# Bounds on the number of DMAs outstanding in the token scatter, the expert-result gather and the final output store

A Trainium2 kernel in raw Bass, reviewed for correctness before it was run.

## The reference

~~~python
import numpy as np
import jax
import jax.numpy as jnp
def _softmax(x, axis=-1):
    return jax.nn.softmax(x, axis=axis)
def _gelu(x):
    return jax.nn.gelu(x, approximate=True)
def _silu(x):
    return jax.nn.silu(x)
def _sigmoid(x):
    return jax.nn.sigmoid(x)
def _layernorm(x, axis=-1, eps=1e-05):
    m = jnp.mean(x, axis=axis, keepdims=True)
    v = jnp.var(x, axis=axis, keepdims=True)
    return (x - m) / jnp.sqrt(v + eps)
def _scatter_add(tgt, idx, src, axis=0):
    return tgt.at[idx].add(src)
def _segment_sum(src, seg, n):
    return jax.ops.segment_sum(src, seg, n)
kernel_name = 'mk_xattn_ffn_d1_seqx_r8_fab4b9'
def setup_inputs(seed: int=0):
    np.random.seed(seed)
    _w = jnp.asarray
    def _rec_inputs():
        import jax
        import jax.numpy as jnp
        _rk = jax.random.key(seed)
        x = -0.000125 + 0.9999 * jax.random.normal(jax.random.fold_in(_rk, 1), (32, 64, 512), jnp.float32)
        _lenS = 64 - jax.random.randint(jax.random.fold_in(_rk, 7), (32,), 0, max(1, 64 // 4) + 1, jnp.int32)
        _lenS2 = 64 - jax.random.randint(jax.random.fold_in(_rk, 8), (32,), 0, max(1, 64 // 4) + 1, jnp.int32)
        _ctx_4096P = jax.random.normal(jax.random.fold_in(_rk, 11), (32, 16, 512), jnp.float32)
        _ctx_4096c = jax.random.dirichlet(jax.random.fold_in(_rk, 511), 0.3 * jnp.ones((16,), jnp.float32), (32, 64))
        _ctx_4096t = jnp.einsum('bsk,bkd->bsd', _ctx_4096c, _ctx_4096P)
        _ctx_4096t = _ctx_4096t * jax.lax.rsqrt(jnp.mean(jnp.square(_ctx_4096t)) + 1e-12) * 0.953939
        ctx_4096 = -1.52775e-05 + 0.999936 * (_ctx_4096t + 0.3 * jax.random.normal(jax.random.fold_in(_rk, 611), (32, 64, 512), jnp.float32))
        return (x, ctx_4096)
    x, ctx_4096 = _rec_inputs()
    def _L0_xattn_setup():
        import jax, jax.numpy as jnp
        import numpy as np
        H = 8
        C = 2
        def _autocorrelation(Q, K, V):
            B, L, D = Q.shape
            d = D // H
            q = Q.reshape(B, L, H, d).transpose(0, 2, 1, 3)
            k = K.reshape(B, L, H, d).transpose(0, 2, 1, 3)
            v = V.reshape(B, L, H, d).transpose(0, 2, 1, 3)
            qf = jnp.fft.fft(q, axis=2)
            kf = jnp.fft.fft(k, axis=2)
            corr = jnp.fft.ifft(qf * jnp.conj(kf), axis=2).real
            topk = int(C * np.log(L))
            w, idx = jax.lax.top_k(corr.transpose(0, 1, 3, 2), topk)
            w = jax.nn.softmax(w, axis=-1)
            pos = jnp.arange(L)[:, None]
            out = jnp.zeros_like(v)
            for i in range(topk):
                g = jnp.minimum(idx[:, :, None, :, i] + pos, L - 1)
                out = out + w[:, :, None, :, i] * jnp.take_along_axis(v, g, axis=2)
            return out.transpose(0, 2, 1, 3).reshape(B, L, D)
        key = jax.random.key(seed)
        k1, k2, k3 = jax.random.split(key, 3)
        B, L, D = (16, 64, 512)
        Q = jax.random.normal(k1, (B, L, D), dtype=jnp.float32)
        K = jax.random.normal(k2, (B, L, D), dtype=jnp.float32)
        V = jax.random.normal(k3, (B, L, D), dtype=jnp.float32)
        return {'Q': Q, 'K': K, 'V': V}
    _L0_xattn_all = _L0_xattn_setup()
    _L0_xattn_in = {k: v for k, v in _L0_xattn_all.items() if k in ()}
    del _L0_xattn_all
    def _L0_ffn_setup():
        import jax, jax.numpy as jnp
        import numpy as np
        HIDDEN = 512
        MOE_INTER = 128
        SHARED_INTER = 512
        NUM_EXPERTS = 16
        TOP_K = 2
        def _moe_forward(x, gate_w, w_gate_up, w_down, shared_w_gate_up, shared_w_down):
            orig_shape = x.shape
            x2 = x.reshape(-1, orig_shape[-1])
            gu_s = x2 @ shared_w_gate_up.T
            g_s, u_s = jnp.split(gu_s, 2, axis=-1)
            shared_out = jax.nn.silu(g_s) * u_s @ shared_w_down.T
            logits = x2 @ gate_w.T
            probs = jax.nn.softmax(logits, axis=-1)
            topk_vals, topk_idx = jax.lax.top_k(probs, TOP_K)
            topk_vals = topk_vals / jnp.sum(topk_vals, axis=-1, keepdims=True)
            combine = jnp.sum(jax.nn.one_hot(topk_idx, NUM_EXPERTS, dtype=x2.dtype) * topk_vals[..., None], axis=1)
            gu = jnp.einsum('th,eih->eti', x2, w_gate_up)
            g, u = jnp.split(gu, 2, axis=-1)
            act = jax.nn.silu(g) * u
            out_e = jnp.einsum('eti,ehi->eth', act, w_down)
            moe_out = jnp.einsum('eth,te->th', out_e, combine)
            return (moe_out + shared_out).reshape(orig_shape)
        key = jax.random.key(seed)
        ks = jax.random.split(key, 6)
        s = 0.02
        hidden_states = jax.random.normal(ks[0], (2, 256, HIDDEN), dtype=jnp.float32)
        gate_w = jax.random.normal(ks[1], (NUM_EXPERTS, HIDDEN), dtype=jnp.float32) * s
        w_gate_up = jax.random.normal(ks[2], (NUM_EXPERTS, 2 * MOE_INTER, HIDDEN), dtype=jnp.float32) * s
        w_down = jax.random.normal(ks[3], (NUM_EXPERTS, HIDDEN, MOE_INTER), dtype=jnp.float32) * s
        shared_w_gate_up = jax.random.normal(ks[4], (2 * SHARED_INTER, HIDDEN), dtype=jnp.float32) * s
        shared_w_down = jax.random.normal(ks[5], (HIDDEN, SHARED_INTER), dtype=jnp.float32) * s
        return {'hidden_states': hidden_states, 'gate_w': gate_w, 'w_gate_up': w_gate_up, 'w_down': w_down, 'shared_w_gate_up': shared_w_gate_up, 'shared_w_down': shared_w_down}
    _L0_ffn_all = _L0_ffn_setup()
    _L0_ffn_in = {k: v for k, v in _L0_ffn_all.items() if k in ('gate_w', 'w_gate_up', 'w_down', 'shared_w_gate_up', 'shared_w_down')}
    del _L0_ffn_all
    return {'x': x, 'ctx_4096': ctx_4096, 'L0_ffn_gate_w': _L0_ffn_in['gate_w'], 'L0_ffn_w_gate_up': _L0_ffn_in['w_gate_up'], 'L0_ffn_w_down': _L0_ffn_in['w_down'], 'L0_ffn_shared_w_gate_up': _L0_ffn_in['shared_w_gate_up'], 'L0_ffn_shared_w_down': _L0_ffn_in['shared_w_down']}
def reference(x, ctx_4096, L0_ffn_gate_w, L0_ffn_w_gate_up, L0_ffn_w_down, L0_ffn_shared_w_gate_up, L0_ffn_shared_w_down):
    import jax
    import jax.numpy as jnp
    def _L0_xattn_ref(Q, K, V):
        import jax, jax.numpy as jnp
        import numpy as np
        H = 8
        C = 2
        def _autocorrelation(Q, K, V):
            B, L, D = Q.shape
            d = D // H
            q = Q.reshape(B, L, H, d).transpose(0, 2, 1, 3)
            k = K.reshape(B, L, H, d).transpose(0, 2, 1, 3)
            v = V.reshape(B, L, H, d).transpose(0, 2, 1, 3)
            qf = jnp.fft.fft(q, axis=2)
            kf = jnp.fft.fft(k, axis=2)
            corr = jnp.fft.ifft(qf * jnp.conj(kf), axis=2).real
            topk = int(C * np.log(L))
            w, idx = jax.lax.top_k(corr.transpose(0, 1, 3, 2), topk)
            w = jax.nn.softmax(w, axis=-1)
            pos = jnp.arange(L)[:, None]
            out = jnp.zeros_like(v)
            for i in range(topk):
                g = jnp.minimum(idx[:, :, None, :, i] + pos, L - 1)
                out = out + w[:, :, None, :, i] * jnp.take_along_axis(v, g, axis=2)
            return out.transpose(0, 2, 1, 3).reshape(B, L, D)
        return _autocorrelation(Q, K, V)
    def _L0_ffn_ref(hidden_states, gate_w, w_gate_up, w_down, shared_w_gate_up, shared_w_down):
        import jax, jax.numpy as jnp
        import numpy as np
        HIDDEN = 512
        MOE_INTER = 128
        SHARED_INTER = 512
        NUM_EXPERTS = 16
        TOP_K = 2
        def _moe_forward(x, gate_w, w_gate_up, w_down, shared_w_gate_up, shared_w_down):
            orig_shape = x.shape
            x2 = x.reshape(-1, orig_shape[-1])
            gu_s = x2 @ shared_w_gate_up.T
            g_s, u_s = jnp.split(gu_s, 2, axis=-1)
            shared_out = jax.nn.silu(g_s) * u_s @ shared_w_down.T
            logits = x2 @ gate_w.T
            probs = jax.nn.softmax(logits, axis=-1)
            topk_vals, topk_idx = jax.lax.top_k(probs, TOP_K)
            topk_vals = topk_vals / jnp.sum(topk_vals, axis=-1, keepdims=True)
            combine = jnp.sum(jax.nn.one_hot(topk_idx, NUM_EXPERTS, dtype=x2.dtype) * topk_vals[..., None], axis=1)
            gu = jnp.einsum('th,eih->eti', x2, w_gate_up)
            g, u = jnp.split(gu, 2, axis=-1)
            act = jax.nn.silu(g) * u
            out_e = jnp.einsum('eti,ehi->eth', act, w_down)
            moe_out = jnp.einsum('eth,te->th', out_e, combine)
            return (moe_out + shared_out).reshape(orig_shape)
        return _moe_forward(hidden_states, gate_w, w_gate_up, w_down, shared_w_gate_up, shared_w_down)
    x = x + _L0_xattn_ref(_layernorm(x, axis=-1), ctx_4096, ctx_4096)
    x = x + _L0_ffn_ref(_layernorm(x, axis=-1), L0_ffn_gate_w, L0_ffn_w_gate_up, L0_ffn_w_down, L0_ffn_shared_w_gate_up, L0_ffn_shared_w_down)
    return x
_drawn_inputs = setup_inputs
def setup_inputs(seed=0):
    import zlib
    import numpy as np
    out = dict(_drawn_inputs(seed))
    spreads = {}
    factors = {'L0_ffn_gate_w': 4.719,
     'L0_ffn_w_gate_up': 4.378,
     'L0_ffn_w_down': 4.408,
     'L0_ffn_shared_w_gate_up': 2.816,
     'L0_ffn_shared_w_down': 2.808}
    for name, (base, spread) in spreads.items():
        noise = np.random.default_rng([zlib.crc32(name.encode()), seed]).standard_normal(out[name].shape)
        drawn = base * np.exp(spread * noise) if base else spread * noise
        out[name] = jnp.asarray(drawn.astype(out[name].dtype))
    for name, factor in factors.items():
        out[name] = (out[name] * factor).astype(out[name].dtype)
    return out
~~~

## The kernel before

This version passed the check below.

Parts that the change does not touch are left out, as marked.

~~~python
from contextlib import ExitStack
import numpy as np
import concourse.bass as bass
from concourse import mybir
F32 = mybir.dt.float32
F32R = mybir.dt.float32r
I32 = mybir.dt.int32
U32 = mybir.dt.uint32
ALU = mybir.AluOpType
ACT = mybir.ActivationFunctionType
AX = mybir.AxisListType
P = 128
SEQS, L, D = 32, 64, 512
TOKENS = SEQS * L
PAIRS = TOKENS // P
KB = D // P
TOPK = 8
SEGS = 2 * KB
E = 16
INTER = 128
SHARED = 512
SB = SHARED // P
CHOICES = 2
SLOT_TILES = (CHOICES * TOKENS + E * (P - 1)) // P
JW = SLOT_TILES + 1
GT = 4
SIZES = (4, 4, 2, 4, 2)
STARTS = (0, 4, 8, 10, 14)
BEFORE = 3
FIRST_AFTER = STARTS[BEFORE]
EPS = 1e-5
TAKEN = -2.0 ** 127
TAKEN_TO_TWO = -2.0 ** -126
XG = 4
YTILES = 4
YBUFS = YTILES * CHOICES
EXPERT = KB * 2 * INTER + D
RING = 3
WORD = 32
SHW = KB * 2 * SHARED + SB * D
BOUNCES = 4
ZEROED = 4
def forward(odd, context):
    t, r = np.arange(L)[:, None], np.arange(32)[None, :]
    angle = np.pi * (2 * r + odd) * t / L
    re, im = np.cos(angle), -np.sin(angle)
    if not odd:
        im[:, 0] = (-1.0) ** t[:, 0]
    if context and odd:
        re[-1] -= re.sum(0)
        im[-1] -= im.sum(0)
    if context and not odd:
        re[-1, 0] += L
    one = np.concatenate([re, im, im, re] if context else [re, im, re, im], axis=1)
    return np.concatenate([one, one])
def inverse(odd, sign, scale):
    t, r = np.arange(L)[None, :], np.arange(32)[:, None]
    angle = np.pi * (2 * r + odd) * t / L
    re_re, re_im = 2 * np.cos(angle) / L, sign * 2 * np.sin(angle) / L
    im_im, im_re = re_re.copy(), -re_im
    if not odd:
        re_re[0], im_im[0] = 1 / L, (-1.0) ** t[0] / L
        re_im[0], im_re[0] = 0.0, 0.0
    return np.concatenate([re_re, im_im, re_im, im_re]) * scale
CONSTANTS = [
    ("minus_half", 1), ("eps", 1), ("minus_one", 1),
    ("even", P), ("odd", P), ("context", 2 * P),
    ("corr", L), ("out_even", L), ("out_odd", L), ("padding", 2 * D - 4 * P - 3 * L),
    ("identity", P), ("group_sum", E), ("earlier", P), ("ones", P), ("count", JW), ("tile_edge", E), ("word_step", E),
]
EARLY = 3 + 4 * P
QUAD, GROUP = 4, 32
def constants():
    p = np.arange(P)
    values = {
        "even": forward(0, False), "odd": forward(1, False),
        "context": np.concatenate([forward(0, True), forward(1, True)], axis=1),
        "corr": inverse(0, 1, 1.0), "out_even": inverse(0, -1, 0.5), "out_odd": inverse(1, -1, 0.5),
        "padding": np.zeros((P, 2 * D - 4 * P - 3 * L)),
        "identity": np.eye(P), "group_sum": np.tile(np.eye(GROUP, E), (P // GROUP, 1)),
        "earlier": np.triu(np.ones((P, P)), 1), "ones": np.ones((P, P)),
        "count": np.tile(np.arange(JW), (P, 1)), "tile_edge": np.tile(np.append(-1, P * np.arange(1, E)), (P, 1)),
        "word_step": np.tile(np.append(np.diff(np.arange(E) % RING * EXPERT * WORD + np.arange(E)), 0), (P, 1)),
        "minus_half": np.full((P, 1), -0.5), "eps": np.full((P, 1), EPS),
        "minus_one": np.full((P, 1), -1.0),
    }
    return np.concatenate([values[n].astype(np.float32) for n, _ in CONSTANTS], axis=1)
def build(nc, x, ctx, consts, gate, w_exp, shw, out):
    with ExitStack() as stack:
        def sb(name, shape, dt=F32):
            return stack.enter_context(nc.sbuf_tensor(name, shape, dt))
        def in_turn(name, width, later):
            with nc.sbuf_tensor(name, [P, width], F32) as first:
                pass
            spare = width - sum(w for _, w, _ in later)
            tenants = [sb(n, [P, w], dt) for n, w, dt in later]
            if spare:
                sb(name + "_spare", [P, spare])
            return first, tenants
        sems = {}
        def sem(name):
            sems[name] = stack.enter_context(nc.semaphore(name))
            return sems[name]
        def wait(eng, s, value):
            if not (isinstance(value, int) and value <= 0):
                eng.wait_ge(s, value)
        def apart(eng, passed):
            eng.sem_inc(passed, 1)
        x2_rows = nc.dram_tensor("x2_rows", [TOKENS, D], F32, kind="Internal").ap()
        xs_rows = nc.dram_tensor("xs_rows", [SLOT_TILES * P, D], F32, kind="Internal").ap()
        y_rows = nc.dram_tensor("y_rows", [SLOT_TILES * P, D], F32, kind="Internal").ap()
        const_sb = sb("const_sb", [P, consts.shape[1]])
        at, C = 0, {}
        for name, width in CONSTANTS:
            C[name] = const_sb[:, at:at + width]
            at += width
        resid = sb("resid", [P, PAIRS * D])
        x2T = sb("x2T", [P, PAIRS * KB * P])
        shw_hi, shw_lo = sb("shw_hi", [P, SHW], F32R), sb("shw_lo", [P, SHW], F32R)
        shw_in, (tokens_hi, tokens_lo, act_hi) = in_turn("shw_in", SHW, [
            ("tokens_hi", GT * D, F32R), ("tokens_lo", GT * D, F32R), ("act_hi", SB * D, F32R)])
        act_lo = sb("act_lo", [P, SB * D], F32R)
        gate_sb = sb("gate_sb", [P, KB * GROUP])
        arena, (sh_act, route_ab, w_hi, w_lo) = in_turn("arena", 21 * D, [
            ("sh_act", 2 * D, F32), ("route_ab", D, F32), ("w_hi", RING * EXPERT, F32R), ("w_lo", RING * EXPERT, F32R)])
        xg_sb = sb("xg_sb", [P, 2 * D])
        silu_sb = sb("silu_sb", [P, D])
        b_at = [0]
        def cut():
            b_at[0] += 1
            return arena[:, (b_at[0] - 1) * D:b_at[0] * D]
        ctx_halves = (act_lo[:, 0:D], act_lo[:, D:2 * D])
        zeros = act_lo[:, 3 * D:4 * D].bitcast(F32)
        matrices_halves = (act_lo[:, 2 * D:2 * D + 2 * P], act_lo[:, 2 * D + 2 * P:2 * D + 4 * P])
        ctx_in = [cut(), cut()]
        xn = silu_sb[:, :]
        ctx_even, ctx_odd = [[cut(), cut()] for _ in range(2)], [[cut(), cut()] for _ in range(2)]
        corr_prod = [cut(), cut()]
        expz, lagw, lagwT = cut(), cut(), cut()
        out_prod = [cut(), cut()]
        odd_prod = [cut(), cut()]
        x2n = [cut(), cut()]
        assert b_at[0] == 21
        totals, cumul = route_ab[:, 0:E * PAIRS], route_ab[:, E * PAIRS:2 * E * PAIRS]
        assert SB * P == D and GT == SB
        weight_in = [x2T[:, 0:EXPERT], x2T[:, GT * D:GT * D + EXPERT]]
        bounce = [x2T[:, i * D:(i + 1) * D] for i in range(BOUNCES)]
        w_raw = [w_lo[:, e * EXPERT:(e + 1) * EXPERT].bitcast(F32) for e in range(RING)]
        spent = EARLY - 4 * P
# ... lines 150 to 154 left out
        y_out = [sh_act[:, 0:D], sh_act[:, D:2 * D]]
        y_in = [arena[:, (3 + i) * D:(4 + i) * D] for i in range(YBUFS)]
        shw_halves, act_halves, tokens_halves = (shw_hi, shw_lo), (act_hi, act_lo), (tokens_hi, tokens_lo)
        stats = [sb(f"stats{i}", [P, 6]) for i in range(2)]
# ... lines 159 to 170 left out
        r_idx = sb("r_idx", [P, PAIRS * 8], U32)
        r_idxf = sb("r_idxf", [P, CHOICES * PAIRS])
        r_exp = sb("r_exp", [P, PAIRS])
        r_sum = sb("r_sum", [P, PAIRS])
        r_w = sb("r_w", [P, CHOICES * PAIRS])
        chosen = [xg_sb[:, k * PAIRS * E:(k + 1) * PAIRS * E] for k in range(CHOICES)]
        chosen_any = xg_sb[:, 2 * PAIRS * E:3 * PAIRS * E]
        route_tmp = xg_sb[:, 3 * PAIRS * E:4 * PAIRS * E]
# ... lines 179 to 183 left out
        e_done = sb("e_done", [P, E], I32)
        pos_f = sb("pos_f", [P, CHOICES * PAIRS])
        pos_i = sb("pos_i", [P, CHOICES * PAIRS], I32)
        tile_sum = sb("tile_sum", [P, JW])
        tile_word = sb("tile_word", [P, JW], I32)
        bank = [stack.enter_context(nc.psum_tensor(f"bank{i}", [P, D], F32)) for i in range(8)]
# ... lines 190 to 215 left out
        top_r_ready, exp_scaled = sem("top_r_ready"), sem("exp_scaled")
        lagw_ready, lagwT_psum, lagwT_ready = sem("lagw_ready"), sem("lagwT_psum"), sem("lagwT_ready")
        w_even_psum, w_odd_psum = sem("w_even_psum"), sem("w_odd_psum")
        out_products_ready, out_psum, resid_ready = sem("out_products_ready"), sem("out_psum"), sem("resid_ready")
        x2n_ready, x2T_psum, x2T_ready = sem("x2n_ready"), sem("x2T_psum"), sem("x2T_ready")
        groups_psum, groups_ready = sem("groups_psum"), sem("groups_ready")
        logits_psum, logits_ready = sem("logits_psum"), sem("logits_ready")
        route_step, route_diff, route_exp = sem("route_step"), sem("route_diff"), sem("route_exp")
        chosen_ready, counts_psum = sem("chosen_ready"), sem("counts_psum")
        tile_word_ready, pos_ready = sem("tile_word_ready"), sem("pos_ready")
        bounced = [sem(f"bounced{i}") for i in range(BOUNCES)]
        scattered = [sem(f"scattered{i}") for i in range(BOUNCES)]
        sh_gate_psum, sh_up_psum, sh_silu = sem("sh_gate_psum"), sem("sh_up_psum"), sem("sh_silu")
        sh_act_ready, sh_out_psum, sh_added = sem("sh_act_ready"), sem("sh_out_psum"), sem("sh_added")
        first_hi = sem("first_hi")
        tokens_hi_ready, tokens_lo_ready = sem("tokens_hi_ready"), sem("tokens_lo_ready")
        act_hi_ready, act_lo_ready = sem("act_hi_ready"), sem("act_lo_ready")
        xg_loaded = [sem(f"xg_loaded{i}") for i in range(XG)]
        xgT_psum, xgT_hi_ready, xgT_ready = sem("xgT_psum"), sem("xgT_hi_ready"), sem("xgT_ready")
        gu_psum, silu_ready = sem("gu_psum"), sem("silu_ready")
        act_ready, actT_psum, actT_hi_ready, actT_ready = sem("act_ready"), sem("actT_psum"), sem("actT_hi_ready"), sem("actT_ready")
        tiles_done, y_ready = sem("tiles_done"), sem("y_ready")
        weights_there = sem("weights_there")
        y_stored = [sem("y_stored0"), sem("y_stored1")]
        y_gathered = [sem(f"y_gathered{i}") for i in range(YBUFS)]
        y_half_added, y_added = sem("y_half_added"), sem("y_added")
        out_stored = sem("out_stored")
        dve_passed, pool_passed = sem("dve_passed"), sem("pool_passed")
        def tile_of(tensor, p):
            return tensor[:, bass.ds(p * D, D)]
        def by_choice(ap, n):
            return ap.rearrange("p (i l) -> p i l", i=n)
        def shared_up_at(c, part, m):
            return c * 2 * SHARED + part * SHARED + m * P
        def shared_down_at(m):
            return KB * 2 * SHARED + m * D
        def segs(ap):
            return ap.rearrange("p (s l) -> p s l", s=SEGS)
        def live(n, d):
            return 0 <= n + d < PAIRS
        def pair(h, b, d):
            return 2 * h + (b + d), (b + d) % 2
        def half(h, b, d):
            return h + (b + d) // 2
        def run(iteration):
            for n in range(-2, PAIRS + 3):
                iteration(n // 2, n % 2, n)
        block = stack.enter_context(nc.Block())
        @block.sync
        def _(sp):
            def load_pair(h, b):
                p = 2 * h + b
                wait(sp, ctx_odd_psum, p - 1)
                wait(sp, stats_done[0], p - 1)
                sp.dma_start(tile_of(resid, p), x[bass.ds(p * P, P), :]).then_inc(x_loaded[b], 16)
                sp.dma_start(ctx_in[b], ctx[bass.ds(p * P, P), :]).then_inc(ctx_loaded[b], 16)
            def iteration(h, b, n):
                if live(n, 2) and n != -2:
                    load_pair(h + 1, b)
                if live(n, -2):
                    p, pb = pair(h, b, -2)
                    sp.wait_ge(x2n_ready, p + 1)
                    sp.dma_start(x2_rows[bass.ds(p * P, P), :], x2n[pb]).then_inc(x2_stored[pb], 16)
                if n == -1:
                    sp.dma_start(shw_in[:, :], shw[:, :]).then_inc(shw_loaded, 16)
                if 4 <= n <= PAIRS - 2:
                    first = (n - 4) * ZEROED
                    count = ZEROED if n < PAIRS - 2 else SLOT_TILES - first
                    rows = xs_rows[bass.ds(first * P, count * P), :].rearrange("(j p) d -> p j d", p=P)
                    sp.dma_start(rows, zeros.unsqueeze(1).to_broadcast([P, count, D])).then_inc(xs_zeroed, 16)
            sp.dma_start(tile_of(resid, 0), x[0:P, :]).then_inc(x_loaded[0], 16)
            sp.dma_start(const_sb[:, 0:EARLY], consts[:, 0:EARLY]).then_inc(early_loaded, 16)
            sp.dma_start(ctx_in[0], ctx[0:P, :]).then_inc(ctx_loaded[0], 16)
            sp.dma_start(const_sb[:, EARLY:], consts[:, EARLY:]).then_inc(const_loaded, 16)
            sp.dma_start(gate_sb[:, :], gate[:, :]).then_inc(gate_loaded, 16)
            sp.wait_ge(zeros_ready, 1)
            run(iteration)
            sp.wait_ge(tokens_lo_ready, GT)
            for t in range(BOUNCES):
                sp.dma_start(bounce[t], x2_rows[t * P:(t + 1) * P, :]).then_inc(bounced[t], 16)
            for e, free in enumerate((w_odd_psum, out_psum, x2T_psum)):
                sp.wait_ge(free, PAIRS)
                if e == 2:
                    for b in range(2):
                        sp.wait_ge(x2_stored[b], 16 * PAIRS // 2)
                sp.dma_start(w_raw[e], w_exp[:, e * EXPERT:(e + 1) * EXPERT]).then_inc(weight_first[e], 16)
            for t in range(BOUNCES, PAIRS):
                buf, turn = t % BOUNCES, t // BOUNCES
                sp.wait_ge(scattered[buf], 16 * CHOICES * turn)
                sp.dma_start(bounce[buf], x2_rows[t * P:(t + 1) * P, :]).then_inc(bounced[buf], 16)
            def load_xg(j):
                wait(sp, xgT_psum, j - XG + 1)
                sp.dma_start(xg[j % XG], xs_rows[j * P:(j + 1) * P, :]).then_inc(xg_loaded[j % XG], 16)
            def store_y(h, b):
                j = 2 * h + b
                sp.wait_ge(y_ready, j + 1)
                sp.dma_start(y_rows[bass.ds(j * P, P), :], y_out[b]).then_inc(y_stored[b], 16)
            for buf in range(BOUNCES):
                sp.wait_ge(scattered[buf], 16 * CHOICES * PAIRS // BOUNCES)
            sp.wait_ge(tile_word_ready, 1)
            for j in range(2 * XG):
                load_xg(j)
            for j in range(2 * XG, SLOT_TILES):
                load_xg(j)
                store_y((j - 2 * XG) // 2, j % 2)
            for j in range(SLOT_TILES - 2 * XG, SLOT_TILES):
                store_y(j // 2, j % 2)
            for t in range(PAIRS):
                sp.wait_ge(y_added, t + 1)
                sp.wait_ge(sh_added, t + 1)
                sp.dma_start(out[bass.ds(t * P, P), :], tile_of(resid, t)).then_inc(out_stored, 16)
            sp.wait_ge(out_stored, 16 * PAIRS)
        @block.tensor
        def _(pe):
            mm = nc.tensor.matmul
            def split_product(ps, a, b, start, stop):
                terms = ((0, 0), (0, 1), (1, 0))
                for n, (i, k) in enumerate(terms):
                    last = mm(ps, a[i], b[k], start=start and n == 0, stop=stop and n == len(terms) - 1)
                return last
            def of_halves(halves, pick):
                return tuple(pick(half) for half in halves)
            def output(p):
                pe.wait_ge(out_products_ready, 2 * p + 2)
                for s in range(2):
                    mm(ps_out[s * L:(s + 1) * L, :], C["out_even"], out_prod[s], start=True, stop=False)
                for s in range(2):
                    last = mm(ps_out[s * L:(s + 1) * L, :], C["out_odd"], odd_prod[s], start=False, stop=True)
                last.then_inc(out_psum, 1)
            def spectra(ps, terms):
                for n, (matrix, moving) in enumerate(terms):
                    for s in range(2):
                        rows = slice(s * L, (s + 1) * L)
                        last = mm(ps[s][:, :], matrix[rows, :], moving[rows, :], start=n == 0, stop=n == len(terms) - 1)
                return last
            def context_terms(odd):
                hi, lo = of_halves(matrices_halves, lambda w: w[:, odd * P:(odd + 1) * P])
                return (hi, ctx_halves[0]), (hi, ctx_halves[1]), (lo, ctx_halves[0])
            def iteration(h, b, n):
                if n == 0:
                    pe.wait_ge(gate_loaded, 16)
                if n == PAIRS:
                    shared_half(0, 0, 1, range(2, 3))
                if live(n, -1):
                    p, _ = pair(h, b, -1)
                    pe.wait_ge(lagw_ready, p + 1)
                    wait(pe, x2T_ready, p - 1)
                    for c in range(KB):
                        cols = slice(c * P, (c + 1) * P)
                        last = nc.tensor.transpose(ps_T[:, cols], lagw[:, cols], C["identity"])
                    last.then_inc(lagwT_psum, 1)
                if live(n, 1):
                    p, pb = pair(h, b, 1)
                    pe.wait_ge(ctx_lo_ready, p + 1)
                    wait(pe, ctx_odd_ready, p)
                    spectra(ps_ctx, context_terms(0)).then_inc(ctx_even_psum, 1)
                if n == PAIRS:
                    shared_half(0, 0, 1, range(3, KB))
                if n == PAIRS + 2:
                    shared_half(0, 1, 1, range(1, 3))
                if live(n, -3):
                    p, pb = pair(h, b, -3)
                    pe.wait_ge(x2T_ready, p + 1)
                    if p % QUAD == QUAD - 1:
                        tokens = x2T[:, (p - QUAD + 1) * D:(p + 1) * D].rearrange("p (t c n) -> p c t n", t=QUAD, c=KB)
                        for c in range(KB):
                            last = mm(ps_logits[c * GROUP:(c + 1) * GROUP, :].rearrange("p (t n) -> p t n", t=QUAD),
                                      gate_sb[:, c * GROUP:(c + 1) * GROUP], tokens[:, c], start=True, stop=True)
                        last.then_inc(groups_psum, 1)
                    if p % QUAD == 0 and p > 0:
                        group_sums(p // QUAD - 1)
                if n == PAIRS + 1:
                    shared_half(0, 1, 0, range(1, KB))
                    shared_half(0, 1, 1, range(1))
                if live(n, -1):
                    p, _ = pair(h, b, -1)
                    pe.wait_ge(lagwT_ready, p + 1)
                    spectra(ps_w_even, ((C["even"], lagwT),)).then_inc(w_even_psum, 1)
                    wait(pe, groups_ready, (p - 1) // QUAD)
                    wait(pe, logits_ready, (p - 2) // QUAD)
                    wait(pe, resid_ready, p)
                    spectra(ps_w_odd, ((C["odd"], lagwT),)).then_inc(w_odd_psum, 1)
                if live(n, 1):
                    p, pb = pair(h, b, 1)
                    pe.wait_ge(xn_ready, p + 1)
                    wait(pe, products_ready, p)
                    wait(pe, out_products_ready, 2 * p - 3)
                    spectra(ps_x, ((C["even"], xn),)).then_inc(x_spectrum, 1)
                if n == PAIRS - 1:
                    pe.wait_ge(tokens_lo_ready, GT)
                    pe.wait_ge(ctx_even_ready, PAIRS)
                    pe.wait_ge(ctx_odd_ready, PAIRS)
                    shared_half(0, 0, 0)
                if live(n, -2):
                    p, pb = pair(h, b, -2)
                    pe.wait_ge(x2n_ready, p + 1)
                    for c in range(KB):
                        cols = slice(c * P, (c + 1) * P)
                        last = nc.tensor.transpose(ps_T[:, cols], x2n[pb][:, cols], C["identity"])
                    last.then_inc(x2T_psum, 1)
                if live(n, 1):
                    p, pb = pair(h, b, 1)
                    pe.wait_ge(ctx_even_ready, p + 1)
                    spectra(ps_ctx, context_terms(1)).then_inc(ctx_odd_psum, 1)
                if n == PAIRS - 1:
                    shared_half(0, 0, 1, range(2))
                if n == PAIRS:
                    pe.wait_ge(out_products_ready, 2 * PAIRS - 1)
                    shared_half(0, 1, 0, range(1))
                if live(n, -1):
                    output(pair(h, b, -1)[0])
                if live(n, 1):
                    p, _ = pair(h, b, 1)
                    if p == 0:
                        pe.wait_ge(const_loaded, 16)
                    pe.wait_ge(products_ready, p + 1)
                    wait(pe, lags_marked, p)
                    for c in range(KB):
                        for s in range(2):
                            last = mm(ps_corr[:, c * P + s * L:c * P + (s + 1) * L], corr_prod[s][:, c * P:(c + 1) * P], C["corr"],
                                      start=True, stop=True)
# ... lines 437 to 695 left out
        def _(dve):
# ... lines 697 to 832 left out
            then(last)
            idxf = r_idxf[:, :].rearrange("p (k t) -> p k t", k=CHOICES)
            then(nc.vector.tensor_copy(idxf, idx[:, :, 0:CHOICES].rearrange("p t k -> p k t")))
            dims = [P, PAIRS, E]
            for k in range(CHOICES):
                last = tt(by_expert(chosen[k]), over(C["count"][:, 0:E], dims, 1), over(idxf[:, k], dims, 2), ALU.is_equal)
            then(last)
            tt(chosen_any, chosen[0], chosen[1], ALU.add).then_inc(chosen_ready, 1)
            def shared_add(g, t):
                dve.wait_ge(sh_out_psum, STARTS[g] + t + 1)
                dst = tile_of(resid, STARTS[g] + t)
                tt(dst, ps_shared[t][:, :], dst, ALU.add).then_inc(sh_added, 1)
            wts = r_w[:, :].rearrange("p (k t) -> p k t", k=CHOICES)
            dve.wait_ge(route_exp, 1)
            then(ts(r_sum[:, :], r_exp[:, :], 1.0, None, ALU.add))
# ... lines 848 to 868 left out
            then(tt(by_expert(totals), by_expert(ps_rank[:, 0:PAIRS * E]), cumul3.rearrange("p e t -> p t e"), ALU.add))
            pos = pos_f[:, :].rearrange("p (k t) -> p k t", k=CHOICES)
            for k in range(CHOICES):
                then(tt(route_tmp, chosen[k], totals, ALU.mult))
                then(nc.vector.reduce_sum(pos[:, k], by_expert(route_tmp), axis=AX.X))
# ... lines 874 to 931 left out
            def add_results(t):
                quad, u = t // YTILES, t % YTILES
                dst = tile_of(resid, t)
                for k in range(CHOICES):
                    buf = u * CHOICES + k
                    dve.wait_ge(y_gathered[buf], 16 * (quad + 1))
                    w = r_w[:, k * PAIRS + t:k * PAIRS + t + 1]
                    if k == 0:
                        stt(dst, y_in[buf], w, dst, ALU.mult, ALU.add).then_inc(y_half_added, 1)
                        dve.wait_ge(y_half_added, t + 1)
                    else:
                        stt(dst, y_in[buf], w, dst, ALU.mult, ALU.add).then_inc(y_added, 1)
            tokens_lo_split(BEFORE, 0)
            expert(SLOT_TILES // 2, 1, SLOT_TILES)
            tokens_lo_split(BEFORE, 1)
            dve.wait_ge(tiles_done, SLOT_TILES + 1)
            for b in range(2):
                dve.wait_ge(y_stored[b], 16 * ((SLOT_TILES + 1 - b) // 2))
            first, second = BEFORE, BEFORE + 1
            for m in range(SB):
                shared_multiply(first, m)
                act_lo_split(first, m)
                for t in ((0,), (1, 2), (3, 4), (5, 6))[m]:
                    add_results(t)
            for t in range(SIZES[second]):
                tokens_lo_split(second, t)
            for t in range(GT):
                shared_add(first, t)
                add_results(7 + t)
            for m in range(SB):
                shared_multiply(second, m)
                act_lo_split(second, m)
                dve.wait_ge(sh_added, STARTS[second])
                add_results(11 + m)
            for t in range(15, PAIRS):
                add_results(t)
            for t in range(SIZES[second]):
                dve.wait_ge(y_added, STARTS[second] + t + 1)
                shared_add(second, t)
        @block.gpsimd
        def _(pool):
            def root(which, p):
                tt = nc.gpsimd.tensor_tensor
                pool.wait_ge(meanvar_ready[which], p + 1)
                wait(pool, (xn_ready, x2n_ready)[which], p)
                tt(negmean[which][:, :], meanvar[which][:, 0:1], C["minus_one"], ALU.mult)
                tt(veps[which][:, :], meanvar[which][:, 1:2], C["eps"], ALU.add).then_inc(veps_ready[which], 1)
                pool.wait_ge(veps_ready[which], p + 1)
                tt(rstd[which][:, :], veps[which][:, :], C["minus_half"], ALU.pow).then_inc(root_ready[which], 1)
                pool.wait_ge(root_ready[which], p + 1)
                tt(shift[which][:, :], negmean[which][:, :], rstd[which][:, :], ALU.mult).then_inc(rstd_ready[which], 1)
            def split_hi(n):
                if 1 <= n <= SHW // D:
                    pool.wait_ge(shw_loaded, 16)
                    nc.gpsimd.tensor_copy(tile_of(shw_hi, n - 1), tile_of(shw_in, n - 1)).then_inc(shw_hi_ready, 1)
            def split_lo(n):
                if 1 <= n <= SHW // D:
                    pool.wait_ge(shw_hi_ready, n)
                    nc.gpsimd.tensor_tensor(tile_of(shw_lo, n - 1), tile_of(shw_in, n - 1), tile_of(shw_hi, n - 1).bitcast(F32),
                                            ALU.subtract).then_inc(shw_lo_ready, 1)
            def split_tokens(t):
                pool.wait_ge(shw_lo_ready, SHW // D)
                pool.wait_ge(x2T_ready, t + 1)
                nc.gpsimd.tensor_copy(tile_of(tokens_hi, t), tile_of(x2T, t)).then_inc(first_hi, 1)
                pool.wait_ge(first_hi, t + 1)
                nc.gpsimd.tensor_tensor(tile_of(tokens_lo, t), tile_of(x2T, t), tile_of(tokens_hi, t).bitcast(F32),
                                        ALU.subtract).then_inc(tokens_lo_ready, 1)
            def iteration(h, b, n):
                if live(n, 1):
                    p, _ = pair(h, b, 1)
                    root(0, p)
                if live(n, -2):
                    p, _ = pair(h, b, -2)
                    root(1, p)
                if n == PAIRS - 2:
                    split_tokens(1)
                split_hi(n)
                split_lo(n)
                if live(n, 0):
                    p, _ = pair(h, b, 0)
                    pool.wait_ge(exp_ready, p + 1)
                    pool.wait_ge(top_r_ready, p + 1)
                    w = segs(expz)
                    nc.gpsimd.tensor_tensor(w, w, top_r[:, :].unsqueeze(2).to_broadcast([P, SEGS, L]),
                                            ALU.mult).then_inc(exp_scaled, 1)
                if live(n, 2) and n != -2:
                    p, pb = pair(h, b, 2)
                    pool.wait_ge(ctx_hi_ready, p + 1)
                    nc.gpsimd.tensor_tensor(ctx_halves[1], ctx_in[pb], ctx_halves[0].bitcast(F32), ALU.subtract).then_inc(ctx_lo_ready, 1)
                if live(n, 0):
                    p, _ = pair(h, b, 0)
                    pool.wait_ge(mask_ready, p + 1)
                    pool.wait_ge(exp_scaled, p + 1)
                    nc.gpsimd.tensor_tensor(lagw, lagw, expz, ALU.mult).then_inc(lagw_ready, 1)
                for t in {PAIRS - 3: (0,), PAIRS - 2: (2, 3)}.get(n, ()):
                    split_tokens(t)
            nc.gpsimd.memset(zeros, 0.0).then_inc(zeros_ready, 1)
            pool.wait_ge(early_loaded, 16)
            run(iteration)
            def weights_turn(e):
                return e % 2, weight_loaded[e % 2], (e - 1) // 2
            def split_weights(e):
                buf, loaded, turn = weights_turn(e)
                raw = weight_in[buf]
                slot = slice(e % RING * EXPERT, (e % RING + 1) * EXPERT)
                pool.wait_ge(loaded, 16 * turn)
                pool.wait_ge(w_ready, e)
                done = pool.value_load(e_done[0:1, e - RING:e - RING + 1], min_val=1, max_val=SLOT_TILES + 1)
                pool.wait_ge(tiles_done, done)
                apart(pool, pool_passed)
                nc.gpsimd.tensor_copy(w_hi[:, slot], raw).then_inc(w_hi_ready, 1)
                pool.wait_ge(w_hi_ready, e + 1)
                nc.gpsimd.tensor_tensor(w_lo[:, slot], raw, w_hi[:, slot].bitcast(F32),
                                        ALU.subtract).then_inc(w_ready, 1)
            def load_weights(e):
                buf, loaded, _ = weights_turn(e)
                nc.gpsimd.dma_start(weight_in[buf], w_exp[:, e * EXPERT:(e + 1) * EXPERT]).then_inc(loaded, 16)
            pool.wait_ge(xs_zeroed, 16 * (PAIRS - 5))
            pool.wait_ge(pos_ready, 1)
            for t in range(PAIRS):
                buf, turn = t % BOUNCES, t // BOUNCES
                pool.wait_ge(bounced[buf], 16 * (turn + 1))
                for k in range(CHOICES):
                    col = k * PAIRS + t
                    nc.gpsimd.indirect_dma_start(xs_rows[:, :], bass.IndirectOffsetOnAxis(ap=pos_i[:, col:col + 1], axis=0),
                                                 bounce[buf], None).then_inc(scattered[buf], 16)
            for buf in range(BOUNCES):
                pool.wait_ge(scattered[buf], 16 * CHOICES * PAIRS // BOUNCES)
            load_weights(4)
            pool.wait_ge(tokens_lo_ready, 2 * GT)
            load_weights(3)
            pool.wait_ge(tile_word_ready, 1)
            for e in range(RING, E):
                split_weights(e)
                if e + 2 < E:
                    pool.wait_ge(w_ready, e + 1)
                    load_weights(e + 2)
            pool.wait_ge(y_stored[0], 16 * ((SLOT_TILES + 1) // 2))
            pool.wait_ge(y_stored[1], 16 * (SLOT_TILES // 2))
            for turn in range(PAIRS * CHOICES // YBUFS):
                for buf in range(YBUFS):
                    u, k = buf // CHOICES, buf % CHOICES
                    t = turn * YTILES + u
                    wait(pool, y_gathered[buf], 16 * turn)
                    wait(pool, y_added, t - YTILES + 1)
                    col = k * PAIRS + t
                    nc.gpsimd.indirect_dma_start(y_in[buf], None, y_rows[:, :],
                                                 bass.IndirectOffsetOnAxis(ap=pos_i[:, col:col + 1], axis=0)).then_inc(y_gathered[buf], 16)
def kernel(x, ctx_4096, L0_ffn_gate_w, L0_ffn_w_gate_up, L0_ffn_w_down, L0_ffn_shared_w_gate_up, L0_ffn_shared_w_down):
    import concourse.bacc as bacc
    from concourse.bass_utils import run_bass_kernel_spmd
    def blocks(w):
        w = np.asarray(w)
        return np.ascontiguousarray(w.reshape(w.shape[0], w.shape[1] // P, P).transpose(2, 1, 0)).reshape(P, -1)
    gu = np.asarray(L0_ffn_w_gate_up).reshape(E, 2 * INTER, KB, P).transpose(3, 0, 2, 1).reshape(P, E, -1)
    down = np.asarray(L0_ffn_w_down).transpose(2, 0, 1)
    arrays = {
        "x": np.ascontiguousarray(x).reshape(TOKENS, D),
        "ctx": np.ascontiguousarray(ctx_4096).reshape(TOKENS, D),
        "consts": constants(),
        "gate": np.ascontiguousarray(np.pad(blocks(L0_ffn_gate_w).reshape(P, KB, E), ((0, 0), (0, 0), (0, GROUP - E)))).reshape(P, -1),
        "w_exp": np.ascontiguousarray(np.concatenate([gu, down], axis=2)).reshape(P, -1),
        "shw": np.concatenate([blocks(L0_ffn_shared_w_gate_up), blocks(L0_ffn_shared_w_down)], axis=1),
    }
    nc = bacc.Bacc("TRN2", target_bir_lowering=False, num_devices=1)
    args = [nc.dram_tensor(n, a.shape, F32, kind="ExternalInput").ap() for n, a in arrays.items()]
    out = nc.dram_tensor("result", (TOKENS, D), F32, kind="ExternalOutput").ap()
    build(nc, *args, out)
    result = run_bass_kernel_spmd(nc, [arrays], core_ids=[0]).results[0]["result"]
    return result.reshape(SEQS, L, D)
~~~

## The change

The change limits how many transfers are outstanding at once in three DMA loops. The Pool scatter into `xs_rows` waits for the scatters of two tiles earlier. The Pool gather from `y_rows` keeps at most `IN_FLIGHT = 3` gathers open, in place of a wait on its own buffer's previous turn. The output store on the SP queue waits until all but the latest of the earlier stores have finished, so about two are open at a time. Results and data layout are meant to stay the same.

~~~diff
--- before.py
+++ after.py
@@ -33,8 +33,9 @@
 TAKEN_TO_TWO = -2.0 ** -126
 XG = 4
 YTILES = 4
 YBUFS = YTILES * CHOICES
+IN_FLIGHT = 3
 EXPERT = KB * 2 * INTER + D
 RING = 3
 WORD = 32
 SHW = KB * 2 * SHARED + SB * D
@@ -322,8 +323,9 @@
                 store_y(j // 2, j % 2)
             for t in range(PAIRS):
                 sp.wait_ge(y_added, t + 1)
                 sp.wait_ge(sh_added, t + 1)
+                wait(sp, out_stored, 16 * (t - 1))
                 sp.dma_start(out[bass.ds(t * P, P), :], tile_of(resid, t)).then_inc(out_stored, 16)
             sp.wait_ge(out_stored, 16 * PAIRS)
         @block.tensor
         def _(pe):
@@ -1050,8 +1052,10 @@
             pool.wait_ge(pos_ready, 1)
             for t in range(PAIRS):
                 buf, turn = t % BOUNCES, t // BOUNCES
                 pool.wait_ge(bounced[buf], 16 * (turn + 1))
+                if t >= 2:
+                    pool.wait_ge(scattered[(t - 2) % BOUNCES], 16 * CHOICES * ((t - 2) // BOUNCES + 1))
                 for k in range(CHOICES):
                     col = k * PAIRS + t
                     nc.gpsimd.indirect_dma_start(xs_rows[:, :], bass.IndirectOffsetOnAxis(ap=pos_i[:, col:col + 1], axis=0),
                                                  bounce[buf], None).then_inc(scattered[buf], 16)
@@ -1071,9 +1075,11 @@
             for turn in range(PAIRS * CHOICES // YBUFS):
                 for buf in range(YBUFS):
                     u, k = buf // CHOICES, buf % CHOICES
                     t = turn * YTILES + u
-                    wait(pool, y_gathered[buf], 16 * turn)
+                    landed = turn * YBUFS + buf - IN_FLIGHT
+                    if landed >= 0:
+                        pool.wait_ge(y_gathered[landed % YBUFS], 16 * (landed // YBUFS + 1))
                     wait(pool, y_added, t - YTILES + 1)
                     col = k * PAIRS + t
                     nc.gpsimd.indirect_dma_start(y_in[buf], None, y_rows[:, :],
                                                  bass.IndirectOffsetOnAxis(ap=pos_i[:, col:col + 1], axis=0)).then_inc(y_gathered[buf], 16)
~~~

## The check

The check is the build for the chip, then a run in the instruction-level simulator with its race detector on. The run must end, and the outputs must be finite and agree with the reference within bounds. The ways it can end:

A. it passes
B. a data race: two accesses to the same memory (SBUF, PSUM or DRAM) that nothing orders, a PSUM bank conflict among them
C. a semaphore race: a wait that different increments can meet, or an increment or clear that is not ordered with a wait and can change what the wait sees
D. deadlock or hang: instructions wait on each other for ever, whether the build finds the cycle, the simulator stops, or the run times out
E. NaN or inf turns up in an output or on the way
F. wrong values: finite, but they differ from the reference by more than the check allows
G. a read of memory that was never written or still holds another tile's data, or an access out of bounds
H. the build refuses the kernel: no space, an operand or instruction that the hardware rules do not allow, or a check of the builder such as low-precision accumulation
I. the chip stops the program with an error

## The review, before the run

Only waits change. Shapes, indices, dtypes, PSUM banks and arithmetic are as in the version that passed. The questions are whether each new wait can be reached, whether the removed wait was needed, and whether each threshold identifies particular increments.

**Scatter loop.** At trip t the new wait is on `scattered[(t - 2) % BOUNCES]` for `16 * CHOICES * ((t - 2) // BOUNCES + 1)`.
- t=2 waits for 32 on buffer 0, where tile 0 issued two DMAs of 16. t=6 waits for 64 on buffer 2, where tiles 2 and 5−3=2's successor is tile 6 itself, so only tile 2 has been issued there and (6−2)//4+1 = 2 must be checked against buffer (6−2)%4 = 0, which tiles 0 and 4 have fed to 64.
- In every trip the threshold equals everything issued on that semaphore so far. The next increment to it comes at trip t+2, later in Pool's own program order.
- Both scatters of a tile are needed, so their order does not matter.
- SP's `sp.wait_ge(scattered[buf], 16 * CHOICES * turn)` is unchanged. The bounce for tile t needs only tile t−4, so there is no cycle. Safe.

**Gather loop.** Number the gathers g = 8·turn + buf. Before g, Pool waits for gather g−3 on `y_gathered[landed % YBUFS]` at `16 * (landed // YBUFS + 1)`.
- For g=8, landed=5, so the wait is for 16 on semaphore 5. For g=11, landed=8, so it is 32 on semaphore 0. Each is the total issued on that semaphore.
- The removed `wait(pool, y_gathered[buf], 16 * turn)` covered g−8. Pool already waited for g−8 at trip g−5, so each semaphore still has one DMA in flight.
- Reuse of `y_in[buf]` is still held by `wait(pool, y_added, t - YTILES + 1)`. DVE passes its own `y_gathered` wait before raising `y_added`, so its wait for one turn precedes the next turn's increment.
- DVE consumes tiles in order, and a gather waits only for earlier gathers and for tile t−4. No deadlock.

**Output store.** `wait(sp, out_stored, 16 * (t - 1))` precedes store t, and every store increments the single semaphore `out_stored`.
- t=0 and t=1 give −16 and 0, which the helper skips. Store 1 is therefore issued with store 0 possibly still in flight.
- At t=2 the wait is for 16, while stores 0 and 1 have 32 to give between them. Store 0 alone can meet it, store 1 alone can meet it, and on the chip so can part of each.
- At t=3 the threshold is 32 out of a possible 48, and store 2 can supply what store 1 has not. This recurs through t=15, with 224 out of 240.
- The waits on `y_added` and `sh_added` order a store after its data. They do not order one store's completion after another's.
- Sharing the SP queue is no cure. The Trainium skill's page "DMA: Bandwidth & Descriptors" says completion is not FIFO per issuing engine, and asks for one semaphore per in-flight slot.

The visible kernel otherwise follows that rule: `y_stored` and `x2_stored` are split by parity, and `xg_loaded`, `bounced` and `y_gathered` are split by buffer. `xs_zeroed` is shared by eleven DMAs but is awaited only at its full 16·11. The old `out_stored` was likewise awaited only at 256.

No data depends on the new intermediate wait. Each store reads its own `resid` tile and writes its own rows of `out`, so values would be right and nothing would hang. The exposure is a semaphore race report: a threshold below the total, with unordered increments able to meet it. The new `out_stored` wait deserves the least trust. The main way to a pass is a detector that treats completions on one SP queue as ordered.

Chances: A 24%, B 3%, C 68%, D 2%, E 0%, F 1%, G 0%, H 1%, I 1%.

Forecast: C

## The result

The version failed with a semaphore race.

~~~text
SemaphoreRace: SP (I-395) waits for semaphore $220 out_stored >= 16, which can be met by SP (I-388) (incremented it to 16) and also by SP (I-391) (incremented it to 32): on hardware the wait may pass after either.
~~~

## The repair

A later version passed the same check. Against the failing version:

~~~diff
--- before.py
+++ after.py
@@ -234,19 +234,19 @@
         xg_loaded = [sem(f"xg_loaded{i}") for i in range(XG)]
         xgT_psum, xgT_hi_ready, xgT_ready = sem("xgT_psum"), sem("xgT_hi_ready"), sem("xgT_ready")
         gu_psum, silu_ready = sem("gu_psum"), sem("silu_ready")
         act_ready, actT_psum, actT_hi_ready, actT_ready = sem("act_ready"), sem("actT_psum"), sem("actT_hi_ready"), sem("actT_ready")
         tiles_done, y_ready = sem("tiles_done"), sem("y_ready")
         weights_there = sem("weights_there")
         y_stored = [sem("y_stored0"), sem("y_stored1")]
         y_gathered = [sem(f"y_gathered{i}") for i in range(YBUFS)]
         y_half_added, y_added = sem("y_half_added"), sem("y_added")
-        out_stored = sem("out_stored")
+        out_stored = [sem("out_stored0"), sem("out_stored1")]
         dve_passed, pool_passed = sem("dve_passed"), sem("pool_passed")
         def tile_of(tensor, p):
             return tensor[:, bass.ds(p * D, D)]
         def by_choice(ap, n):
             return ap.rearrange("p (i l) -> p i l", i=n)
         def shared_up_at(c, part, m):
             return c * 2 * SHARED + part * SHARED + m * P
         def shared_down_at(m):
             return KB * 2 * SHARED + m * D
@@ -318,21 +318,22 @@
                 load_xg(j)
             for j in range(2 * XG, SLOT_TILES):
                 load_xg(j)
                 store_y((j - 2 * XG) // 2, j % 2)
             for j in range(SLOT_TILES - 2 * XG, SLOT_TILES):
                 store_y(j // 2, j % 2)
             for t in range(PAIRS):
                 sp.wait_ge(y_added, t + 1)
                 sp.wait_ge(sh_added, t + 1)
-                wait(sp, out_stored, 16 * (t - 1))
-                sp.dma_start(out[bass.ds(t * P, P), :], tile_of(resid, t)).then_inc(out_stored, 16)
-            sp.wait_ge(out_stored, 16 * PAIRS)
+                wait(sp, out_stored[t % 2], 16 * (t // 2))
+                sp.dma_start(out[bass.ds(t * P, P), :], tile_of(resid, t)).then_inc(out_stored[t % 2], 16)
+            for b in range(2):
+                sp.wait_ge(out_stored[b], 16 * PAIRS // 2)
         @block.tensor
         def _(pe):
             mm = nc.tensor.matmul
             def split_product(ps, a, b, start, stop):
                 terms = ((0, 0), (0, 1), (1, 0))
                 for n, (i, k) in enumerate(terms):
                     last = mm(ps, a[i], b[k], start=start and n == 0, stop=stop and n == len(terms) - 1)
                 return last
             def of_halves(halves, pick):
~~~

## Why

**The fault.** All sixteen output stores increment one semaphore, and the change added a wait on it inside the loop:

`wait(sp, out_stored, 16 * (t - 1))`
`sp.dma_start(out[bass.ds(t * P, P), :], tile_of(resid, t)).then_inc(out_stored, 16)`

At t=0 the threshold is −16 and at t=1 it is 0. The `wait` helper drops both, so store 1 is issued with no wait on store 0. At t=2 the threshold is 16, while stores 0 and 1 are both issued and have 32 to give.

No wait orders the completion of store 0 before that of store 1. The intervening waits on `y_added` and `sh_added` concern the data that a store reads, not an earlier store. Either store can therefore lift the count to 16.

**The message.** It names a wait on `out_stored >= 16`, and only t=2 produces that threshold. In the simulated run one SP instruction (I-388) raised the count to 16 and another (I-391) raised it to 32. Those are the first and second increments of the semaphore, so they belong to stores 0 and 1. The detector objects because the order seen in that run is not guaranteed.

The same arithmetic holds on later trips. Before store t, 16·t has been issued and 16·(t−1) is awaited, so the threshold is always one store short of the total. At t=15 it is 224 of 240. The tool reported only the first case.

The version before the change used the same shared semaphore and passed. Its only wait was `sp.wait_ge(out_stored, 16 * PAIRS)`, which is 256 and needs all sixteen stores. A wait for the full total cannot be met until every increment has arrived, in whatever order.

**The repair.** Two changes act together. `out_stored` becomes two semaphores chosen by `t % 2`, and the wait becomes `wait(sp, out_stored[t % 2], 16 * (t // 2))`.

- At t=2 the wait is for 16 on semaphore 0, to which only store 0 has been issued.
- At t=3 it is for 16 on semaphore 1, to which only store 1 has been issued.
- At t=15 it is for 112 on semaphore 1, fed by the seven stores 1, 3, …, 13.

Every threshold now equals everything issued on that semaphore, so only one set of increments can meet it. Store t really waits for store t−2, and each semaphore has at most one store in flight. This removes the ambiguity itself, so it is a cure and does not merely quiet the check. The intended bound of two open stores is kept.

The final loop, which waits for `16 * PAIRS // 2` (128) on each semaphore, follows from the split. It replaces the old wait for 256 and is not what removes the race.

**Lines not involved.** The repair leaves the new scatter wait, the gather wait with `IN_FLIGHT` and the removal of the old `y_gathered` wait as they were, and the version passed. Those thresholds are totals on per-buffer semaphores, so they have no part in the failure.

**Not settled.** The message does not show whether I-395 is a separate wait or store 2 carrying it. No run shows whether removing the inner wait alone would pass with the other edits in place. That it would is likely, since the earlier kernel had no such wait (not run).

## On a chip

The wait could pass early on a chip, because the Trainium skill's page "DMA: Bandwidth & Descriptors" says that two DMAs in flight on one semaphore can fill each other's count. By the code the harm would be only that more than two stores are open at once, since the 16 increments that may be missing can be spread over several stores: each store reads its own `resid` tile and writes its own rows of `out`, and the last wait still needs the full 256. No chip run is shown.

## The review in hindsight

The deciding step was right: "Store 0 alone can meet it, store 1 alone can meet it" at t=2, with 16 awaited out of 32. The tool named the same wait and the same pair of increments. The review also separated this from shared semaphores awaited only at their full total, such as `xs_zeroed` and the old `out_stored`. It gave the main route to a pass as a detector that orders completions on one SP queue, and the run rules that out.

One real flaw lies in the scatter section. The t=6 line first says "t=6 waits for 64 on buffer 2" and corrects itself in the same sentence. Since (6−2)%4 is 0, the semaphore is `scattered[0]`, fed to 64 by tiles 0 and 4. The conclusion that the scatter waits are safe holds, as the passing repair leaves them untouched.

## What to carry to other kernels

When a change adds an intermediate wait to limit outstanding DMAs, compare each threshold with the total already issued on that semaphore at that point. If the threshold is smaller and the increments are unordered, several sets of completions can meet it, even when one engine issues them all. A shared counter that passed with a single wait at its full total can become a semaphore race once it is awaited part-way. Use one semaphore per in-flight slot, and check that every wait equals all that has been issued on it.
